# A change to a kernel

A Trainium2 kernel in raw Bass. Each change is traced through the code before it is run; then its result is given, and at the end why.

## The inputs

From the reference program:

~~~python
kernel_name = 'mk_adaln_d2_jaxref_r8_3e0628'
~~~

The reference program's inputs, by name, type and shape:

~~~text
L0_attn_x: float32 [8, 512, 128]
L0_attn_w: float32 [128]
L0_attn_u: float32 [128]
L0_attn_time_mix_k: float32 [1, 1, 128]
L0_attn_time_mix_v: float32 [1, 1, 128]
L0_attn_time_mix_r: float32 [1, 1, 128]
L0_attn_Wk: float32 [128, 128]
L0_attn_Wv: float32 [128, 128]
L0_attn_Wr: float32 [128, 128]
L0_attn_Wo: float32 [128, 128]
L0_ffn_weight: float32 [128, 128]
L0_ffn_bias: float32 [128]
L0_c: float32 [8, 128]
L0_wmod: float32 [128, 768]
L1_attn_w_cq: float32 [128, 96]
L1_attn_g_qnorm: float32 [96]
L1_attn_w_dq_nope: float32 [96, 512]
L1_attn_w_dq_rope: float32 [96, 1024]
L1_attn_w_ckv: float32 [128, 32]
L1_attn_g_kvnorm: float32 [32]
L1_attn_w_dk_nope: float32 [32, 512]
L1_attn_w_dv: float32 [32, 512]
L1_attn_w_krope: float32 [128, 64]
L1_attn_w_imp: float32 [128, 1]
L1_attn_w_selk: float32 [128, 1536]
L1_attn_w_selv: float32 [128, 512]
L1_attn_w_wink: float32 [128, 1536]
L1_attn_w_winv: float32 [128, 512]
L1_attn_w_gate: float32 [128, 3]
L1_attn_w_proj: float32 [512, 128]
L1_ffn_wf: float32 [128, 128]
L1_ffn_uf: float32 [128, 128]
L1_ffn_bf: float32 [128]
L1_ffn_wi: float32 [128, 128]
L1_ffn_ui: float32 [128, 128]
L1_ffn_bi: float32 [128]
L1_ffn_wc: float32 [128, 128]
L1_ffn_uc: float32 [128, 128]
L1_ffn_bc: float32 [128]
L1_ffn_wo: float32 [128, 128]
L1_ffn_uo: float32 [128, 128]
L1_ffn_bo: float32 [128]
L1_ffn_in_c: float32 [128]
L1_c: float32 [8, 128]
L1_wmod: float32 [128, 768]
~~~

## The kernel

This version passes the check below. Parts that the changes do not touch are left out, as marked.

~~~python
from contextlib import ExitStack
import concourse.bass as bass
import numpy as np
from concourse import mybir
ALU = mybir.AluOpType
ACT = mybir.ActivationFunctionType
F32 = mybir.dt.float32
BF16 = mybir.dt.bfloat16
FP16 = mybir.dt.float16
FP8 = mybir.dt.float8e4
AX_X = mybir.AxisListType.X
ds = bass.ds
P = 128
B, T = 8, 512
NT = T // P
HEADS, NOPE, ROPE, VH = 16, 32, 64, 32
HALF = ROPE // 2
QD = NOPE + ROPE
HG = P // NOPE
NG = HEADS // HG
QL, KVL = 96, 32
KEEP = 32
MXB = 32
LN_EPS, RMS_EPS = 1e-5, 1e-6
MASKED = -1e30
FP6_TO_FP8 = 1.0 / 64
WIDE = [("c", 2 * B), ("vecs", 10), ("ident", P), ("wkT", P), ("wvT", P), ("wrT", P), ("woT", P), ("ffn", P),
        ("cqkv", QL + KVL), ("kr", ROPE), ("krsw", ROPE), ("gate", 3), ("imp", 1),
        ("selk", 3 * NG * P), ("selv", HEADS * VH), ("wink", 3 * NG * P), ("winv", HEADS * VH), ("proj", NG * P),
        ("wfT", P), ("ufT", P), ("wiT", P), ("uiT", P), ("wcT", P), ("ucT", P), ("wo2T", P), ("uoT", P),
        ("cos", T), ("sin", T), ("mask", P), ("iota", KEEP)]
WIDE_AT, _at = {}, 0
for _name, _n in WIDE:
    WIDE_AT[_name] = (_at, _n)
    _at += _n
WIDE_N = _at
VECS = ["w", "u", "tmk", "tmv", "tmr", "bf", "bi", "bc", "bo", "in_c"]
DQ_N = 3 * NG * P
KV_N = 2 * HEADS * VH
LAT_N = DQ_N + 1
TILES = (3, 1, 0, 2)
def units(groups):
    return [(q, h, a, t) for q in range(groups) for a in range(2) for h in range(HG) for t in TILES]
def scores_at(a, t):
    return KEEP if a == 0 and t < NT - 1 else 0
GU = len(units(1))
GR = GU // NT
T_LAG, L_LAG, V_LAG = 2, 3, 5
PROJ = ["x1q", "x2q", "nq", "x1k", "x2k", "nk3", "nk1", "vw", "vl"]
READER = {"op": "dve", "ks": "dve"}
def group_tasks(q, g, last=False, first=False):
# ... lines 52 to 58 left out
    if g == 2 and not last:
        steps["op"] = 11
        proj = (1, 2, 4, 7, 8, 13, 14, 16, 17)
        extra = [(20, "cqkv"), (23, "kr"), (25, "krsw"), (27, "sel"), (28, "ks"), (30, "nqT")]
    if g == 3 and not last:
        steps["op"] = 11
# ... lines 65 to 73 left out
START = [(n, name, 0) for n, name in enumerate(["cqkv", "kr", "krsw", "sel", "ks", "nqT", "vs"] + PROJ)]
FIRST = group_tasks(0, 0, first=True)
FULL = sum([group_tasks(q, (q + 1) % NG) for q in range(NG)], [])
TAIL = ["ocT", "op", "z4T", "gf", "gi", "gc"]
LAST = sum([group_tasks(q, q + 1, last=True) for q in range(NG - 1)], []) + \
    [(10 ** 6 + n, name, NG - 2 if n < 2 else 0) for n, name in enumerate(TAIL)]
def readers(tasks, who):
    return sum(READER.get(name, "act") == who for _, name, _ in tasks)
# ... lines 82 to 85 left out
        before = [] if tasks is START else START if tasks is FIRST else START + FIRST
# ... lines 87 to 99 left out
    def filled(self, name, k=0):
        return self.filled0 + (self.index[name, k] + 1)
    def read(self, name, k=0):
        n = self.index[name, k]
        who = READER.get(name, "act")
        return (self.act0 if who == "act" else self.dve0) + readers(self.tasks[:n + 1], who)
    def at(self, step, who=None):
        for s, name, k in self.tasks:
            if s == step and (who is None or READER.get(name, "act") == who):
                return name, k
        return None
    def g(self, k):
        return (self.g0 + k) % NG
    def col(self, s):
        return s - s % NT + self.units[s][3]
class Steps:
    def __init__(self, eng, sem):
        self.eng, self.sem, self.base, self.n, self.total = eng, sem, 0, 0, 0
    def loop(self, i, per_turn):
        self.base, self.n, self.per = self.total + i * per_turn, 0, per_turn
    def end_loop(self, turns):
        assert self.n == self.per, f"{self.sem}: {self.n} steps in a turn, not {self.per}"
        self.total += turns * self.per
        self.base, self.n = self.total, 0
    def end_part(self):
        self.total += self.n
        self.base, self.n = self.total, 0
    def __call__(self, ins):
        self.n += 1
        ins.then_inc(self.sem, 1)
        return self.n
    def settle(self, n=None):
        self.eng.wait_ge(self.sem, self.base + (self.n if n is None else n))
def build(nc, wide_d, mods_d, lat_d, row_d, x_d, out_d):
    with ExitStack() as ctx:
        def sb(name, shape, dt=F32):
            return ctx.enter_context(nc.sbuf_tensor(name, shape, dt))
        def sem(name):
            return ctx.enter_context(nc.semaphore(name))
        bank = [ctx.enter_context(nc.psum_tensor(f"bank{n}", [P, 512], F32)) for n in range(8)]
        W = sb("W", [P, WIDE_N])
        def w(name, lo=0, n=None):
            at, size = WIDE_AT[name]
            return W[:, at + lo:at + lo + (size - lo if n is None else n)]
        def vec(name):
            return w("vecs", VECS.index(name), 1)
        LW = sb("LW", [P, LAT_N])
        X = sb("X", [P, B * T])
        HT = sb("HT", [P, B * T])
        garow1 = sb("garow1", [P, B, P])
        modc = sb("modc", [P, 12, B])
        stat1 = sb("stat1", [P, B * NT, 2])
# ... lines 152 to 158 left out
        gtc = sb("gtc", [P, 2, 3])
        impd = sb("impd", [P, B, B])
        identB = sb("identB", [P, P], BF16)
        maskB = sb("maskB", [P, P], BF16)
        ones_row = sb("ones_row", [1, P])
        one = sb("one", [P, 1])
        ARENA_N = 32960
        arena = sb("arena", [P, ARENA_N])
        class Carve:
            def __init__(self):
                self.at = 0
            def __call__(self, *shape):
                n = int(np.prod(shape))
                got = arena[:, self.at:self.at + n]
                self.at += n
                assert self.at <= ARENA_N, self.at
                if len(shape) > 1:
                    names = "abcd"[:len(shape)]
                    sizes = {x: s for x, s in zip(names, shape)}
                    got = got.rearrange(f"p ({' '.join(names)}) -> p {' '.join(names)}", **sizes)
                return got
        cv = Carve()
        wmod = cv(2, 6 * P)
        modrow = cv(B, 4, P)
        brow = cv(B, P)
        bias0 = cv(P)
# ... lines 185 to 218 left out
        V = [[cv(NT * HG * 3 * VH // 2).bitcast(BF16).rearrange("p (t h n v) -> p (t h) n v", t=NT, h=HG, n=3)
# ... lines 220 to 235 left out
        KS = cv(NG, HG, KEEP)
# ... lines 237 to 250 left out
        cv = Carve()
        ho = cv(2, T)
        hg = cv(2, T)
        ob = cv(B, NT, P)
        sm = [0]
        def few(*shape):
            n = int(np.prod(shape))
            got = small[:, sm[0]:sm[0] + n]
            sm[0] += n
            assert sm[0] <= 256
            if len(shape) == 2:
                got = got.rearrange("p (a b) -> p a b", b=shape[1])
            return got
        st6, mv, rstd = few(NT, 6), few(NT, 2), few(NT)
        st6a, mva, rstda = few(NT, 6), few(NT, 2), few(NT)
        vpe = few(NT)
        mxs = few(NT, P // MXB)
        mxi = few(NT, P // MXB)
        mxo = few(NT, P // MXB)
        ss = few(2, NT)
        rr = few(2, NT)
        nm2 = few(16)
        l2 = few(16)
        c2 = few(16)
        lr = few(NT)
        gmx = few(B)
        gsm = few(B)
        m8 = few(8)
        nwn = cst[:, 0:1]
        wn = cst[:, 1:2]
        hbf = cst[:, 2:3]
        hbi = cst[:, 3:4]
        mhalf = cst[:, 4:12]
        s_mods = sem("mods_loaded")
        s_wide = sem("weights_loaded")
        s_x = sem("x_loaded")
        s_dve = sem("dve_steps")
        s_act = sem("act_steps")
        s_pool = sem("pool_steps")
        s_set = sem("pool_setup_done")
        s_all = sem("layer0_done")
        s_tc = sem("silu_tanh")
        s_silu = sem("silu_ready")
        s_modc = sem("modc_in_psum")
        s_modcr = sem("modc_read")
        s_rows = sem("modrow_in_psum")
        s_rowsa = sem("modrow_read_by_act")
        s_rowsd = sem("garow_read_by_dve")
        s_ew = sem("exp_w")
        s_wd = sem("wd_ready")
        s_wdT = sem("wdT_in_psum")
        s_setup = sem("dve_setup_done")
        s_var = sem("variance_ready")
        s_rstd = sem("rstd_ready")
        s_z = sem("z_ready")
        s_zT = sem("zT_in_psum")
        s_h = sem("h_ready")
        s_mix = sem("mixed_ready")
        s_k = sem("k_in_psum")
        s_v = sem("v_in_psum")
        s_r = sem("r_in_psum")
        s_arg = sem("exponents_ready")
        s_exp = sem("exps_ready")
        s_tr = sem("tanh_r_ready")
        s_rw = sem("rwkv_ready")
        s_wog = sem("gated_wo_ready")
        s_y = sem("attn0_in_psum")
        s_xd = sem("xd_ready")
        s_xdT = sem("xdT_in_psum")
        s_xdTr = sem("xdT_read")
        s_ffn = sem("ffn0_in_psum")
# ... lines 322 to 355 left out
        s_ga = sem("shared_bank_read_by_act")
        s_gd = sem("shared_bank_read_by_dve")
        s_ksc = sem("selected_keys_in_group_buffer")
        s_s2 = sem("selected_scores_ready")
        s_s2m = sem("selected_scores_shifted")
        s_p2 = sem("selected_probs_ready")
        s_p2n = sem("selected_probs_normed")
        s_vp = sem("values_in_psum")
        s_vh = sem("values_high_ready")
        s_vr = sem("values_rest_ready")
        s_vs = sem("values_split")
        s_z4 = sem("z4_ready")
        s_z4T = sem("z4T_in_psum")
        s_h4 = sem("h4_ready")
        s_c = sem("cell_ready")
        s_gp = sem("gates_in_psum")
        s_gt = sem("gates_ready")
        s_op = sem("out_in_psum")
        s_ho = sem("out_tanh_ready")
        s_hg = sem("out_gated")
        s_oT = sem("outT_in_psum")
        s_ob = sem("out_rows_ready")
        s_st = sem("stored")
        block = ctx.enter_context(nc.Block())
        @block.sync
        def _(sp):
            c_at = WIDE_AT["ident"][0] + P
            sp.dma_start(W[:, 0:c_at], wide_d[:, 0:c_at]).then_inc(s_mods, 16)
            sp.dma_start(wmod, mods_d.rearrange("p (l n) -> p l n", l=2)).then_inc(s_mods, 16)
            mid = WIDE_AT["cqkv"][0]
            sp.dma_start(W[:, c_at:mid], wide_d[:, c_at:mid]).then_inc(s_wide, 16)
            sp.dma_start(bias0[0:1], row_d).then_inc(s_wide, 16)
            xv = x_d.rearrange("b (j p) c -> p b j c", p=P)
            for b in range(B):
                sp.dma_start(X[:, b * T:(b + 1) * T].rearrange("p (j c) -> p j c", c=P), xv[:, b]).then_inc(s_x, 16)
            sp.dma_start(W[:, mid:], wide_d[:, mid:]).then_inc(s_wide, 16)
            sp.dma_start(LW[:], lat_d).then_inc(s_wide, 16)
            def lay(stage, dst, part, moved):
                for j in range(HG):
                    sp.dma_start(dst[part * NOPE:(part + 1) * NOPE, j, :],
                                 stage[j * NOPE:(j + 1) * NOPE, :]).then_inc(moved, 16)
            def lay_group(turn, k, shared=None):
                par, p = turn.g(k) % 2, turn.p0 + k
                sp.wait_ge(s_rope, p * 2 + 1)
                lay(stX1, Qb[:, par], 1, s_lx)
                lay(stX2, Qb[:, par], 2, s_lx)
                if shared is not None:
                    sp.wait_ge(s_krA, shared * (16 * HG) + 16 * HG)
                    for j in range(HG):
                        sp.dma_start(Kb[0][NOPE:QD, 1, j, KEEP:], Kb[0][NOPE:QD, 0, j, KEEP:]).then_inc(s_krB, 16)
                sp.wait_ge(s_ga, turn.read("nq", k))
                lay(stN, Qb[:, par], 0, s_ln)
                sp.wait_ge(s_rope, p * 2 + 2)
                lay(stX1, Kb[1][:, par], 1, s_lx)
                lay(stX2, Kb[1][:, par], 2, s_lx)
                sp.wait_ge(s_ga, turn.read("nk1", k))
                lay(stM, Kb[1][:, par], 0, s_lk)
                lay(stN, Kb[0][:, par, :, KEEP:], 0, s_ln)
            def lay_selected():
                for part in range(3):
                    for j in range(HG):
                        sp.dma_start(KS[part * NOPE:(part + 1) * NOPE, :, j, :],
                                     ksp[j * NOPE:(j + 1) * NOPE, part]).then_inc(s_ksm, 16)
            def lay_shared(b):
                sp.wait_ge(s_kr, b + 1)
                for j in range(HG):
                    sp.dma_start(Kb[0][NOPE:QD, 0, j, KEEP:], stX1[0:ROPE]).then_inc(s_krA, 16)
            sp.wait_ge(s_ksd, 1)
            lay_selected()
            lay_shared(0)
            lay_group(Turn(START), 0)
            lay_group(Turn(FIRST), 1, shared=0)
            with sp.Fori(0, B - 1) as i:
                turn = Turn(FULL, i)
                lay_group(turn, 1)
                lay_group(turn, 2)
                sp.wait_ge(s_ksd, i + 2)
                lay_selected()
                lay_shared(i + 1)
# ... lines 435 to 439 left out
            o_v = out_d.rearrange("b (j p) c -> p b j c", p=P)
            with sp.Fori(0, B // 2) as i:
                for e in range(2):
                    sp.wait_ge(s_ob, i * 2 + e + 1)
                    sp.dma_start(o_v[:, ds(i * 2 + e, 1)].rearrange("p b j c -> p (b j) c"), ob[:, ds(i * 2 + e, 1)].rearrange("p b j c -> p (b j) c")).then_inc(s_st, 16)
            sp.wait_ge(s_st, 16 * B)
        @block.gpsimd
        def _(pool):
            step = Steps(pool, s_pool)
            pool.memset(mhalf, -0.5)
            pool.memset(cells[:], 0.0)
            for n, eps in enumerate((LN_EPS, QL * RMS_EPS, KVL * RMS_EPS)):
                pool.memset(epsc[:, n], eps)
            pool.memset(ones_row[:], 1.0)
# ... lines 454 to 457 left out
            pool.memset(bb[:, 0:1], 0.0)
            pool.memset(impd[:], 0.0)
            pool.memset(ones8[0:B], 1.0).then_inc(s_set, 1)
            pool.wait_ge(s_set, 1)
            def deviation(count, var, out):
                if not (isinstance(count, int) and count == 1):
                    pool.wait_ge(s_rstd, count - 1)
                pool.wait_ge(s_var, count)
                step(pool.tensor_tensor(vpe, var[:, :, 1], epsc[:, 0], ALU.add))
                step.settle()
                pool.tensor_tensor(out, vpe, mhalf[:, 0:NT], ALU.pow).then_inc(s_rstd, 1)
            def gate_wo(b):
                return pool.tensor_tensor(wog, w("woT"), modrow[:, ds(b, 1), 0].rearrange("p a c -> p (a c)"), ALU.mult)
            def gate_ffn(b):
                return pool.tensor_tensor(wdg, wdT, modrow[:, ds(b, 1), 3].rearrange("p a c -> p (a c)"), ALU.mult)
            pool.wait_ge(s_setup, 1)
            deviation(1, mva, rstda)
# ... lines 475 to 508 left out
            def shared_key(turn, moved):
                pool.wait_ge(s_ga, turn.read("krsw"))
                step(pool.tensor_tensor(rt[0:ROPE, 2], rt[0:ROPE, 0], w("cos")[0:ROPE], ALU.mult))
                step(pool.tensor_tensor(rt[0:ROPE, 3], rt[0:ROPE, 1], w("sin")[0:ROPE], ALU.mult))
                step.settle()
                if moved is not None:
                    pool.wait_ge(s_lx, moved * (16 * 4 * HG))
                pool.tensor_tensor(stX1[0:ROPE], rt[0:ROPE, 2], rt[0:ROPE, 3], ALU.add).then_inc(s_kr, 1)
                pool.wait_ge(s_kr, turn.nb + 1)
            def rms(turn):
                pool.wait_ge(s_ga, turn.read("cqkv"))
                step(pool.tensor_tensor(rr, ss, epsc[:, 1:3], ALU.add))
                step.settle()
                pool.tensor_tensor(rr, rr, mhalf.rearrange("p (a j) -> p a j", a=2), ALU.pow).then_inc(s_rr, 1)
            def gate_proj(b):
                for g in range(NG):
                    gate_row = garow1[:, ds(b, 1)].rearrange("p a c -> p (a c)")
                    made = pool.tensor_tensor(projg[:, g], w("proj", g * P, P), gate_row, ALU.mult)
                made.then_inc(s_projg, 1)
            ones_hv = one[:].rearrange("p (h v) -> p h v", h=1).to_broadcast([P, NT * HG, VH])
            def split_values(turn, k):
                for n, name in ((0, "vw"), (1, "vl")):
# ... lines 531 to 541 left out
            def norm_out(b):
                pool.wait_ge(s_var, b + (3 * B + 1))
                step(pool.tensor_tensor(vpe, mv[:, :, 1], epsc[:, 0], ALU.add))
                step.settle()
                pool.tensor_tensor(rstd, vpe, mhalf[:, 0:NT], ALU.pow).then_inc(s_rstd, 1)
# ... lines 547 to 559 left out
            with pool.Fori(0, B - 1) as i:
                step.loop(i, STEPS_POOL_C)
                turn = Turn(FULL, i)
                rope(turn, "q", 1)
                rope(turn, "k", 1)
                split_values(turn, 1)
                rope(turn, "q", 2)
                rope(turn, "k", 2)
                pool.wait_ge(s_g, turn.filled("vw", 2))
                pool.tensor_tensor(hTc, HT[:, ds(i * T + T, T)], one[:].to_broadcast([P, T]), ALU.mult).then_inc(s_hTc, 1)
                split_values(turn, 2)
                rms(turn)
                shared_key(turn, turn.p0 + 3)
                rope(turn, "q", 3)
                rope(turn, "k", 3)
                split_values(turn, 3)
                rope(turn, "q", 4)
                rope(turn, "k", 4)
                norm_out(i)
                pool.wait_ge(s_g, turn.filled("op", NG - 2))
                gate_proj(i + 1)
                split_values(turn, 4)
            step.end_loop(B - 1)
            turn = Turn(LAST, B - 1)
            rope(turn, "q", 1)
            rope(turn, "k", 1)
            split_values(turn, 1)
            rope(turn, "q", 2)
            rope(turn, "k", 2)
            split_values(turn, 2)
            norm_out(B - 1)
        @block.scalar
        def _(act):
            A = act.activation
            act.wait_ge(s_mods, 32)
            A(silt, w("c"), ACT.Tanh, scale=0.5).then_inc(s_tc, 1)
            act.wait_ge(s_wide, 64)
            A(nwn, vec("w"), ACT.Exp).then_inc(s_ew, 1)
            for b in range(B):
                act.wait_ge(s_rows, b + 1)
                A(modrow[:, b].rearrange("p a c -> p (a c)"), bank[1 + b % 2][:], ACT.Copy).then_inc(s_rowsa, 1)
            act.wait_ge(s_setup, 1)
            def mix_input(b):
                act.wait_ge(s_zT, b + 1)
                A(hA[:, 1:T + 1], bank[0][:], ACT.Identity, bias=modc[:, 0, ds(b, 1)],
                  scale=modc[:, 1, ds(b, 1)]).then_inc(s_h, 1)
            def receptance(b):
                act.wait_ge(s_r, b + 1)
                A(tr, bank[3][:], ACT.Tanh, scale=0.5).then_inc(s_tr, 1)
            def exponentials(b):
                act.wait_ge(s_arg, b + 1)
                A(ex[:, 0:2], ex[:, 0:2], ACT.Exp)
                A(ex[:, 2:4], ex[:, 2:4], ACT.Exp, scale=-1.0).then_inc(s_exp, 1)
            def ffn_input(b):
                act.wait_ge(s_xdT, b + 1)
                A(xdT, bank[5][:], ACT.Copy).then_inc(s_xdTr, 1)
            def attention_input(b):
                act.wait_ge(s_z3T, b + 1)
                A(HT[:, ds(b * T, T)], bank[7][:], ACT.Identity, bias=modc[:, 6, ds(b, 1)],
                  scale=modc[:, 7, ds(b, 1)], accum_out=hsum[:, ds(b, 1)]).then_inc(s_h3, 1)
            mix_input(0)
            receptance(0)
            exponentials(0)
            with act.Fori(0, B - 1) as i:
                mix_input(i + 1)
                receptance(i + 1)
                ffn_input(i)
                exponentials(i + 1)
                attention_input(i)
            ffn_input(B - 1)
            attention_input(B - 1)
            act.wait_ge(s_gs, 1)
            A(gates[:], gates[:], ACT.Exp, scale=1.0 / T).then_inc(s_ge, 1)
            act.wait_ge(s_mid, 1)
            def positive(sem_, value):
                if not (isinstance(value, int) and value == 0):
                    act.wait_ge(sem_, value)
            def read(turn, name, k):
                act.wait_ge(s_g, turn.filled(name, k))
                G, p, g = bank[7], turn.p0 + k, turn.g(k)
                if name in ("kr", "krsw"):
                    if not turn.tasks is START:
                        act.wait_ge(s_rope, (turn.p0 + 3) * 2)
                    last = A(rt[0:ROPE, name == "krsw"], G[0:ROPE], ACT.Copy)
                elif name[0] == "x":
                    positive(s_rope, p * 2 + (name[2] == "k"))
# ... lines 646 to 657 left out
                elif name == "sel":
                    last = A(sel4, G[:, 0:KEEP].rearrange("p (a k) -> p a k", a=1).to_broadcast([P, HG, KEEP]), ACT.Identity,
                             bias=modc[:, 6, ds(turn.nb, 1)], scale=modc[:, 7, ds(turn.nb, 1)])
                elif name == "cqkv":
# ... lines 662 to 664 left out
                    for j in range(NT):
                        for a, (lo, hi) in enumerate(((0, QL), (QL, P))):
                            at = slice(j * P + lo, j * P + hi)
                            last = A(latT[:, at], G[:, at], ACT.Square, accum_out=ss[:, a, j:j + 1])
# ... lines 669 to 689 left out
            def selected_keys(turn, k):
                if turn.g(k) == 0:
                    act.wait_ge(s_ksm, turn.nb * (16 * 3 * HG) + 16 * 3 * HG)
                A(Kb[0][0:QD, turn.g(k) % 2, :, 0:KEEP], KS[0:QD, turn.g(k)], ACT.Copy).then_inc(s_ksc, 1)
            def attend(turn):
                n_units, u0 = len(turn.units), turn.u0
# ... lines 696 to 748 left out
        def _(v):
            step = Steps(v, s_dve)
            TS, TT, STT, CP = v.tensor_scalar, v.tensor_tensor, v.scalar_tensor_tensor, v.tensor_copy
            def relay():
                step.settle()
                CP(cells[:, 1:2], cells[:, 0:1])
            def stats(src, part=st6, out=mv):
                for j in range(NT):
                    last = v.bn_stats(part[:, j], src(j))
                step(last)
                relay()
                for j in range(NT):
                    last = v.bn_aggr(out[:, j], part[:, j])
                last.then_inc(s_var, 1)
            def quantise(src, out, codes, nb):
                blocks = src.rearrange("p (n m) -> p n m", m=MXB)
                step(v.tensor_reduce(mxs_(nb), blocks, AX_X, ALU.max, apply_absolute_value=True))
                step.settle()
                step(TS(mxs_(nb), mxs_(nb), 1.0 / 7.5, 1e-30, ALU.mult, ALU.max))
                step.settle()
                step(v.reciprocal(mxi_(nb), mxs_(nb)))
                step(TS(mxo_(nb), mxs_(nb), 1.0 / FP6_TO_FP8, None, ALU.mult))
                step.settle()
                step(TS(mxi_(nb), mxi_(nb), FP6_TO_FP8, None, ALU.mult))
                relay()
                codes = codes.rearrange("p (n m) -> p n m", m=MXB)
                step(TT(codes, blocks, mxi_(nb, 1).to_broadcast([P, nb, MXB]), ALU.mult, saturate=False))
                relay()
                return TT(out.rearrange("p (n m) -> p n m", m=MXB), codes, mxo_(nb, 1).to_broadcast([P, nb, MXB]), ALU.mult)
            def view(x):
                def f(n, one=0):
                    flat = x.rearrange("p a b -> p (a b)")[:, 0:n]
                    return flat.rearrange("p (n o) -> p n o", o=1) if one else flat
                return f
            mxs_, mxi_, mxo_ = view(mxs), view(mxi), view(mxo)
            def gate_fix(x, ta, tb):
                step(TS(ta, x, 0.0, 2.0, ALU.is_ge, ALU.mult))
                step(STT(tb, x, -1.0, x, ALU.mult, ALU.max))
                step.settle()
                step(TS(tb, tb, 0.25, None, ALU.max))
                step.settle()
                step(STT(x, ta, -1.0, tb, ALU.add, ALU.mult))
            v.wait_ge(s_tc, 1)
            step(STT(silt, silt, 1.0, w("c"), ALU.add, ALU.mult))
            step.settle()
            TS(silu, silt, 0.5, None, ALU.mult).then_inc(s_silu, 1)
            v.wait_ge(s_wide, 64)
            v.wait_ge(s_set, 1)
            step(TS(w("woT"), w("woT"), 0.5, None, ALU.mult))
            step(TS(LW[0:QL, 0:DQ_N], LW[0:QL, 0:DQ_N], LW[0:QL, DQ_N:LAT_N], (QL / QD) ** 0.5, ALU.mult, ALU.mult))
            step(TS(LW[QL:P, 0:KV_N], LW[QL:P, 0:KV_N], LW[QL:P, DQ_N:LAT_N], float(KVL) ** 0.5, ALU.mult, ALU.mult))
            step(TS(w("kr"), w("kr"), 1.0 / HEADS, None, ALU.mult))
            step(TS(w("krsw", 0, HALF), w("krsw", 0, HALF), -1.0 / HEADS, None, ALU.mult))
            step(TS(w("krsw", HALF, HALF), w("krsw", HALF, HALF), 1.0 / HEADS, None, ALU.mult))
            step(CP(impd[:].rearrange("p a b -> p (a b)")[:, 0:B * B:B + 1], w("imp").to_broadcast([P, B])))
            step(CP(identB[:], w("ident")))
            step(CP(maskB[:], w("mask")))
            step(TS(hbf, vec("bf"), 0.5, None, ALU.mult))
            step(TS(hbi, vec("bi"), 0.5, None, ALU.mult))
            v.wait_ge(s_ew, 1)
            step(TS(wn, nwn, -1.0, None, ALU.mult))
            v.wait_ge(s_modc, 1)
            step(CP(modc[:].rearrange("p a b -> p (a b)"), bank[0][:, 0:12 * B]))
            step.settle()
            for n in (1, 4, 7, 10):
                step(TS(modc[:, n], modc[:, n], 1.0, None, ALU.add))
            gate_fix(modc[:, 11], gmx, gsm)
            quantise(w("ffn"), xd[:, 0], q8[:, 0:P], P // MXB).then_inc(s_wd, 1)
            for b in range(B):
                v.wait_ge(s_rows, b + 1)
                CP(garow1[:, b], bank[3 + b % 2][:, 0:P]).then_inc(s_rowsd, 1)
            v.wait_ge(s_wdT, 1)
            step(CP(wdT, bank[5][:, 0:P]))
            v.wait_ge(s_rowsa, B)
            v.wait_ge(s_rowsd, B)
            ta, tb = ex[:, 0:2].rearrange("p a b -> p (a b)"), ex[:, 2:4].rearrange("p a b -> p (a b)")
            ta, tb = (y.rearrange("p (b c) -> p b c", b=B) for y in (ta, tb))
            for x in (modrow[:, :, 0], modrow[:, :, 3], garow1[:]):
                gate_fix(x, ta, tb)
                step.settle()
            step(TS(modrow[:, :, 2], modrow[:, :, 2], 1.0, None, ALU.add))
            step(TT(brow[0:1], modrow[0:1, :, 3], bias0[0:1].rearrange("p (a c) -> p a c", a=1).to_broadcast([1, B, P]),
                    ALU.mult))
            step.settle()
            v.engine_nop().then_inc(s_setup, 4) if False else TS(gsm, gmx, 1.0, None, ALU.mult).then_inc(s_setup, 1)
            step.end_part()
            v.wait_ge(s_x, 16 * B)
            def tile(b, j):
                return X[:, ds(b * T + j * P, P)]
            def normed(dst, src, mean, dev):
                for j in range(NT):
                    last = TS(dst[:, j], src(j), mean[:, j, 0:1], dev[:, j:j + 1], ALU.subtract, ALU.mult)
                return last
            def norm_mix(b):
                stats(lambda j: tile(b, j), st6a, mva)
            def normed_mix(b, count):
                v.wait_ge(s_rstd, count)
                normed(z, lambda j: tile(b, j), mva, rstda).then_inc(s_z, 1)
            def mixes(b):
                v.wait_ge(s_h, b + 1)
                step(TT(shift, hA[:, 1:T + 1], hA[:, 0:T], ALU.subtract))
                step.settle()
                for n, name in enumerate(("tmk", "tmv", "tmr")):
                    STT(mix[:, n], shift, vec(name), hA[:, 0:T], ALU.mult, ALU.add).then_inc(s_mix, 1)
            def maxima(b):
                v.wait_ge(s_k, b + 1)
                step(v.tensor_tensor_scan(pp[:, 1:T + 1], wn.to_broadcast([P, T]), bank[1][:], -1e38, ALU.add, ALU.max))
                step.settle()
                step(TT(qd, bank[1][:], pp[:, 0:T], ALU.subtract))
                step.settle()
                TS(ex[:, 0], qd, vec("u"), 0.0, ALU.add, ALU.min)
                TS(ex[:, 1], qd, wn, 0.0, ALU.subtract, ALU.min)
                TS(ex[:, 2], qd, vec("u"), 0.0, ALU.add, ALU.max)
                TS(ex[:, 3], qd, wn, 0.0, ALU.subtract, ALU.max).then_inc(s_arg, 1)
            def wkv(b):
                v.wait_ge(s_exp, b + 1)
                v.wait_ge(s_v, b + 1)
                step(TT(ev, ex[:, 1], bank[2][:], ALU.mult))
                step(TT(num, ex[:, 0], bank[2][:], ALU.mult))
                step(v.tensor_tensor_scan(bb[:, 1:T + 1], ex[:, 3], ex[:, 1], 0.0, ALU.mult, ALU.add))
                step.settle()
                step(v.tensor_tensor_scan(aa[:, 1:T + 1], ex[:, 3], ev, 0.0, ALU.mult, ALU.add))
                step.settle()
                step(TT(den, ex[:, 2], bb[:, 0:T], ALU.mult))
                step(TT(num2, ex[:, 2], aa[:, 0:T], ALU.mult))
                step.settle()
                step(TT(den, den, ex[:, 0], ALU.add))
                step(TT(num, num, num2, ALU.add))
                step.settle()
                step(v.reciprocal(den, den))
                step.settle()
                step(TT(num, num, den, ALU.mult))
                step.settle()
                v.wait_ge(s_tr, b + 1)
                STT(rw, tr, 1.0, num, ALU.add, ALU.mult).then_inc(s_rw, 1)
            def norm_ffn(b):
                v.wait_ge(s_y, b + 1)
                step(TT(x1.rearrange("p a c -> p (a c)"), X[:, ds(b * T, T)], bank[4][:], ALU.add))
                step.settle()
                stats(lambda j: x1[:, j])
            def modulated_ffn(b, count):
                v.wait_ge(s_rstd, count)
                step(normed(h2, lambda j: x1[:, j], mv, rstd))
                step.settle()
                step(TT(h2, h2, modrow[:, ds(b, 1), 2].to_broadcast([P, NT, P]), ALU.mult))
                step.settle()
                step(TT(h2, h2, modrow[:, ds(b, 1), 1].to_broadcast([P, NT, P]), ALU.add))
                step.settle()
            def quantised_ffn():
                quantise(h2.rearrange("p a c -> p (a c)"), xd.rearrange("p a c -> p (a c)"), q8, NT * P // MXB).then_inc(s_xd, 1)
            def norm_attention(b):
                v.wait_ge(s_ffn, b + 1)
                step(TT(X[:, ds(b * T, T)], x1.rearrange("p a c -> p (a c)"), bank[6][:], ALU.add))
                relay()
                stats(lambda j: tile(b, j))
            def normed_attention(b, count):
                v.wait_ge(s_rstd, count)
                normed(z3, lambda j: tile(b, j), mv, rstd).then_inc(s_z3, 1)
                step(CP(stat1[:, ds(b * NT, NT), 0], mv[:, :, 0]))
                step(CP(stat1[:, ds(b * NT, NT), 1], rstd))
            norm_mix(0)
            normed_mix(0, 1)
            mixes(0)
            maxima(0)
            wkv(0)
            step.end_part()
            with v.Fori(0, B - 1) as i:
                step.loop(i, STEPS_A)
                norm_mix(i + 1)
                norm_ffn(i)
                normed_mix(i + 1, i * 3 + 2)
                modulated_ffn(i, i * 3 + 3)
                mixes(i + 1)
                quantised_ffn()
                maxima(i + 1)
                norm_attention(i)
                wkv(i + 1)
                normed_attention(i, i * 3 + 4)
            step.end_loop(B - 1)
            norm_ffn(B - 1)
            modulated_ffn(B - 1, 3 * B - 1)
            quantised_ffn()
            norm_attention(B - 1)
            normed_attention(B - 1, 3 * B)
            step.settle()
            step.end_part()
            v.wait_ge(s_sc, 1)
            step(CP(sc8[0:B], bank[0][0:B]))
            step(CP(scw[0:B], bank[0][0:B]))
            step.settle()
            for n in range(KEEP // 8):
                step(v.max(m8[0:B], scw[0:B]))
                step.settle()
                step(v.match_replace(scw[0:B], m8[0:B], scw[0:B], -3e38))
                step.settle()
            step(TT(scr[0:B], sc8[0:B], scw[0:B], ALU.not_equal))
            step.settle()
            step(v.tensor_tensor_scan(rnk[0:B], ones8[0:B], scr[0:B], 0.0, ALU.mult, ALU.add))
            step.settle()
            TT(rnk[0:B], rnk[0:B], scr[0:B], ALU.mult).then_inc(s_rank, 1)
            v.wait_ge(s_gl, 1)
            step(CP(gates[:].rearrange("p b n -> p (b n)"), bank[1][:, 0:3 * B]))
            step.settle()
            step(v.tensor_reduce(gmx, gates[:], AX_X, ALU.max))
            step.settle()
            TT(gates[:], gates[:], gmx.rearrange("p (b o) -> p b o", o=1).to_broadcast([P, B, 3]), ALU.subtract).then_inc(s_gs, 1)
            v.wait_ge(s_ge, 1)
            step(v.tensor_reduce(gsm, gates[:], AX_X, ALU.add))
            step.settle()
            step(v.reciprocal(gsm, gsm))
            step.settle()
            step(TT(gates[:], gates[:], gsm.rearrange("p (b o) -> p b o", o=1).to_broadcast([P, B, 3]), ALU.mult))
            v.wait_ge(s_rankT, 1)
            step(CP(rankT[:].rearrange("p j b -> p (j b)"), bank[2][:, 0:NT * B]))
            step.settle()
            v.wait_ge(s_h3, B)
            v.wait_ge(s_pool, 3 * B)
            TS(gmx, gsm, 1.0, None, ALU.mult).then_inc(s_mid, 1)
            step.end_part()
            def tokens(b, j):
                return TS(zc[:, j], X[:, ds(b * T + j * P, P)], stat1[:, ds(b * NT + j, 1), 0],
                          stat1[:, ds(b * NT + j, 1), 1], ALU.subtract, ALU.mult)
            def pick(b, j):
                return TS(onehot[:, j], w("iota"), rankT[:, j, ds(b, 1)], None, ALU.is_equal)
            def read(turn, name, k):
                v.wait_ge(s_g, turn.filled(name, k))
                G = bank[7]
                if name == "op":
                    TT(X[:, ds(turn.b * T, T)], X[:, ds(turn.b * T, T)], G[:], ALU.add).then_inc(s_gd, 1)
                else:
                    kp = G[:, 0:3 * NG * KEEP].rearrange("p (a g k) -> p a g k", a=3, g=NG)
                    cosk = w("cos", 0, KEEP).rearrange("p (o k) -> p o k", o=1).to_broadcast([P, NG, KEEP])
                    sink = w("sin", 0, KEEP).rearrange("p (o k) -> p o k", o=1).to_broadcast([P, NG, KEEP])
                    step(TT(ksp[:, 1], kp[:, 1], cosk, ALU.mult))
                    step(TT(kst, kp[:, 2], sink, ALU.mult))
# ... lines 984 to 987 left out
                    step(TT(kst, kp[:, 2], cosk, ALU.mult))
                    CP(ksp[:, 0], kp[:, 0]).then_inc(s_gd, 1)
                    step.settle()
                    TT(ksp[:, 2], ksp[:, 2], kst, ALU.add).then_inc(s_ksd, 1)
            def norm_latents(b):
                v.wait_ge(s_rr, b + 1)
                rb = rr.rearrange("p a (j o) -> p a j o", o=1)
                TT(lat[:, :, 0:QL], lat[:, :, 0:QL], rb[:, 0].to_broadcast([P, NT, QL]), ALU.mult)
                TT(lat[:, :, QL:P], lat[:, :, QL:P], rb[:, 1].to_broadcast([P, NT, KVL]), ALU.mult).then_inc(s_nq, 1)
            def normed_out(b):
                v.wait_ge(s_rstd, b + (3 * B + 1))
                v.wait_ge(s_ksm, (b + 1 if isinstance(b, int) else b + 2) * (16 * 3 * HG))
                for j in range(NT):
                    made = TS(z4[:, j], X[:, ds(b * T + j * P, P)], mv[:, j, 0:1], rstd[:, j:j + 1], ALU.subtract, ALU.mult)
                made.then_inc(s_z4, 1)
            def cell_forget(turn):
                v.wait_ge(s_ga, turn.read("gc"))
                step(STT(gf, gf, 1.0, c_st, ALU.add, ALU.mult))
            def cell_input():
                return step(STT(gi, gi, 1.0, gg, ALU.add, ALU.mult))
            def cell_sum(before):
                step.settle(before)
                return step(TT(gf, gf, gi, ALU.add))
            def cell_new(before):
                step.settle(before)
                TS(c_st, gf, 0.5, None, ALU.mult).then_inc(s_c, 1)
            def attend(turn):
                n_units, u0, r0, p0 = len(turn.units), turn.u0, turn.r0, turn.p0
                mark = {}
                def gate_of(q, a):
                    return gtc[:, int(turn.first or q == NG - 1), a:a + 1]
                p2v = p2.rearrange("p (n k) -> p n k", k=KEEP)
                def selected_shifted(q):
                    v.wait_ge(s_s2, p0 + (q + 1))
                    step(v.tensor_reduce(nm2, p2v, AX_X, ALU.max, negate=True))
                    step.settle()
                    TT(p2v, p2v, nm2.rearrange("p (n o) -> p n o", o=1).to_broadcast([P, 16, KEEP]), ALU.add).then_inc(s_s2m, 1)
                def selected_sums(q):
                    v.wait_ge(s_p2, p0 + (q + 1))
                    mark["l2"] = step(v.tensor_reduce(l2, p2v, AX_X, ALU.add))
                def selected_inverse():
                    step.settle(mark["l2"])
                    mark["l2"] = step(v.reciprocal(l2, l2))
                def selected_normed(q):
                    step.settle(mark["l2"])
                    STT(p2v, p2v, gate_of(q, 1), l2.rearrange("p (n o) -> p n o", o=1).to_broadcast([P, 16, KEEP]),
                        ALU.mult, ALU.mult).then_inc(s_p2n, 1)
                def row_sum(r):
                    v.wait_ge(s_pv, u0 + NT * (r + 1))
                    step.settle(mark.get("row", 0))
                    mark["lr"] = step(v.reciprocal(lr, lsum[:, r * NT:(r + 1) * NT]))
                    parts = bank[5 + r % 2][:, 0:NT * 3 * VH].rearrange("p (t n v) -> p t v n", t=NT, n=3)
                    v.tensor_reduce(red, parts, AX_X, ALU.add).then_inc(s_red, 1)
                def row_normed(r):
                    q, h, a, _ = turn.units[r * NT]
                    step.settle(max(mark["lr"], mark.get("tmp", 0)))
                    v.wait_ge(s_red, r0 + (r + 1))
                    if h == 0 and a == 0 and not turn.first:
                        v.wait_ge(s_g, turn.filled("ocT", q - 1))
                    lb = lr.rearrange("p (t o) -> p t o", o=1).to_broadcast([P, NT, VH])
                    mark["row"] = step(STT(tmp if a else oc[:, :, h], red, gate_of(q, 2 * a), lb, ALU.mult, ALU.mult))
                def row_added(r):
                    q, h, a, _ = turn.units[r * NT]
                    if a == 0:
                        return
                    step.settle(mark["row"])
                    mark["tmp"] = step(TT(oc[:, :, h], oc[:, :, h], tmp, ALU.add))
                    if h == HG - 1:
                        step.settle()
                        v.wait_ge(s_ga, turn.read("o2", q))
                        TT(oc, oc, o2, ALU.add).then_inc(s_comb, 1)
                        v.wait_ge(s_comb, p0 + (q + 1))
                for s in range(n_units + V_LAG + 3):
# ... lines 1061 to 1100 left out
                    if g == 0 and not turn.first:
                        if at == 0:
                            step(CP(gtc[:, 1], gates[:, ds(turn.nb, 1)].rearrange("p b n -> p (b n)")))
                        if at == 13:
                            v.wait_ge(s_gd, turn.read("op", q - 1))
                            CP(cells[:, 1:2], cells[:, 0:1])
                            stats(lambda j: X[:, ds(turn.b * T + j * P, P)])
                        if at == 16:
# ... lines 1109 to 1124 left out
            norm_latents(0)
            step(CP(gtc[:, 1], gates[:, 0]))
            TS(c_st, vec("in_c").to_broadcast([P, T]), 1.0, None, ALU.mult).then_inc(s_c, 1)
            step.settle()
            attend(Turn(FIRST))
            step.end_part()
            with v.Fori(0, B - 1) as i:
                step.loop(i, STEPS_C)
                step(CP(gtc[:, 0], gates[:, ds(i, 1)].rearrange("p b n -> p (b n)")))
                attend(Turn(FULL, i))
            step.end_loop(B - 1)
            step(CP(gtc[:, 0], gates[:, B - 1]))
            turn = Turn(LAST, B - 1)
            attend(turn)
            read(turn, "op", NG - 2)
            v.wait_ge(s_gd, turn.read("op", NG - 2))
            CP(cells[:, 1:2], cells[:, 0:1])
            stats(lambda j: X[:, ds((B - 1) * T + j * P, P)])
            normed_out(B - 1)
# ... lines 1144 to 1154 left out
        def _(pe):
            MM = pe.matmul
            ident = w("ident")
            pe.wait_ge(s_silu, 1)
            for l in range(2):
# ... lines 1160 to 1163 left out
            for b in range(B):
                if b >= 2:
                    pe.wait_ge(s_rowsa, b - 1)
                    pe.wait_ge(s_rowsd, b - 1)
                MM(bank[1 + b % 2][:], silu[:, b:b + 1].to_broadcast([P, P]), wmod[:, 0, 2 * P:6 * P], start=True, stop=True)
                MM(bank[3 + b % 2][:, 0:P], silu[:, B + b:B + b + 1].to_broadcast([P, P]), wmod[:, 1, 2 * P:3 * P],
                   start=True, stop=True).then_inc(s_rows, 1)
            pe.wait_ge(s_wd, 1)
            pe.transpose(bank[5][:, 0:P], xd[:, 0], ident).then_inc(s_wdT, 1)
            pe.wait_ge(s_setup, 1)
            def turn(dst, src):
                for j in range(NT):
                    last = pe.transpose(dst[:, j * P:(j + 1) * P], src[:, j], ident)
                return last
            def project_mixes(b):
                pe.wait_ge(s_z, b + 1)
                turn(bank[0], z).then_inc(s_zT, 1)
                for n, (name, s_out) in enumerate((("wkT", s_k), ("wvT", s_v), ("wrT", s_r))):
                    pe.wait_ge(s_mix, b * 3 + n + 1)
                    MM(bank[1 + n][:], w(name), mix[:, n], start=True, stop=True).then_inc(s_out, 1)
            def project_out(b):
                pe.wait_ge(s_rw, b + 1)
                pe.wait_ge(s_wog, b + 1)
                for j in range(NT):
                    last = MM(bank[4][:, j * P:(j + 1) * P], rw[:, j * P:(j + 1) * P], wog, start=True, stop=True)
                last.then_inc(s_y, 1)
            def ffn(b):
                pe.wait_ge(s_xd, b + 1)
                turn(bank[5], xd).then_inc(s_xdT, 1)
                MM(bank[6][:].rearrange("p (j c) -> p j c", c=P), ones_row[:],
                   brow[0:1, ds(b, 1)].to_broadcast([1, NT, P]), start=True, stop=False)
                pe.wait_ge(s_xdTr, b + 1)
                pe.wait_ge(s_wog, b + 2)
                for j in range(NT):
                    last = MM(bank[6][:, j * P:(j + 1) * P], xdT[:, j * P:(j + 1) * P], wdg, start=False, stop=(j == NT - 1))
                last.then_inc(s_ffn, 1)
            def turn_attention(b):
                pe.wait_ge(s_z3, b + 1)
                turn(bank[7], z3).then_inc(s_z3T, 1)
# ... lines 1203 to 1212 left out
            for b in range(B):
                last = MM(bank[0][0:B], impd[:, b], HT[:, b * T:(b + 1) * T], start=(b == 0), stop=(b == B - 1))
            last.then_inc(s_sc, 1)
            for b in range(B):
                last = MM(bank[1][:, 3 * b:3 * b + 3], hsum[:, b:b + 1].to_broadcast([P, P]), w("gate"), start=True, stop=True)
            last.then_inc(s_gl, 1)
            pe.wait_ge(s_rank, 1)
            for j in range(NT):
                last = pe.transpose(bank[2][:, j * B:(j + 1) * B], rnk[0:B, j * P:(j + 1) * P], ident[0:B, 0:B])
            last.then_inc(s_rankT, 1)
            pe.wait_ge(s_mid, 1)
            def project(dst, name, g):
                if name == "nk1":
                    return MM(dst[:], LW[QL:P, g * P:(g + 1) * P], latT[QL:P], start=True, stop=True)
                part = {"n": 0, "1": 1, "2": 2}[name[0] if name[0] == "n" else name[1]]
                col = (part * NG + g) * P
                if name.endswith("q"):
                    return MM(dst[:], LW[0:QL, col:col + P], latT[0:QL], start=True, stop=True)
                return MM(dst[:], w("wink", col, P), hTc, start=True, stop=True)
            def fill(turn, name, k):
# ... lines 1233 to 1239 left out
                G, g, p = bank[7], turn.g(k), turn.p0 + k
                if name in ("kr", "krsw"):
                    last = MM(G[0:ROPE], w(name), hTc, start=True, stop=True)
                elif name == "sel":
# ... lines 1244 to 1262 left out
                elif name == "vl":
                    for t in range(NT):
                        last = MM(G[:, t * P:(t + 1) * P], latT[QL:P, t * P:(t + 1) * P],
                                  LW[QL:P, HEADS * VH + g * P:HEADS * VH + (g + 1) * P], start=True, stop=True)
                elif name == "p2T":
                    pe.wait_ge(s_p2n, p + 1)
# ... lines 1269 to 1292 left out
            def attend(turn):
                n_units, u0, p0 = len(turn.units), turn.u0, turn.p0
                for s in range(n_units + V_LAG):
                    if s < n_units:
# ... lines 1297 to 1310 left out
                        skip = 0 if lo or a else KEEP
                        query = lambda t: Qb[0:QD, g % 2, h, t * P:(t + 1) * P]
                        if lo and t == 0:
                            MM(bank[s % 3][:, lo + n:lo + n + KEEP], query(NT - 1), Kb[0][0:QD, g % 2, h, 0:KEEP],
                               start=True, stop=True)
                        MM(bank[s % 3][:, 0:lo + n], query(t), Kb[a][0:QD, g % 2, h, skip:skip + lo + n],
                           start=True, stop=False)
                        MM(bank[s % 3][:, lo + t * P:lo + n], identB[:], maskB[:], start=False, stop=True).then_inc(s_qk, 1)
                    k = s - V_LAG
                    if 0 <= k < n_units:
# ... lines 1321 to 1334 left out
                    if 0 <= k < n_units:
# ... lines 1336 to 1339 left out
                        for c in range(t + 1):
                            last = pe.transpose(bank[3 + k % 2][:, c * P:(c + 1) * P], Pb[:, k % 4, c * P:(c + 1) * P], ident)
                        last.then_inc(s_pT, 1)
                    task = turn.at(s)
# ... lines 1344 to 1356 left out
            with pe.Fori(0, B // 2) as i:
# ... lines 1358 to 1360 left out
                for e in range(2):
                    pe.wait_ge(s_hg, i * 2 + e + 1)
                    for j in range(NT):
                        last = pe.transpose(bank[2 + e][:, j * P:(j + 1) * P], hg[:, e, j * P:(j + 1) * P], ident)
                    last.then_inc(s_oT, 1)
STEPS_A, STEPS_C, STEPS_POOL_A, STEPS_POOL_C = 29, 103, 3, 68
def _wide(d):
    f = np.ascontiguousarray
    group = lambda m, part: [m.reshape(m.shape[0], HEADS, QD)[:, g * HG:(g + 1) * HG, part].reshape(m.shape[0], P)
                             for g in range(NG)]
    parts = [slice(0, NOPE), slice(NOPE, NOPE + HALF), slice(NOPE + HALF, QD)]
    keys = lambda m: [x for part in parts for x in group(m, part)]
    kr = d["L1_attn_w_krope"]
    k = np.arange(0, ROPE, 2, dtype=np.float32) / np.float32(ROPE)
    angle = np.outer(np.arange(T, dtype=np.float32), np.float32(1.0) / np.power(np.float32(10000.0), k)).astype(np.float32)
    cos = np.tile(np.cos(angle).T, (HG, 1)).astype(np.float32)
    sin = np.tile(np.sin(angle).T, (HG, 1)).astype(np.float32)
    mask = np.where(np.arange(P)[None, :] > np.arange(P)[:, None], MASKED, 0.0).astype(np.float32)
    cols = [d["L0_c"].T, d["L1_c"].T]
    cols += [d[n].reshape(P, 1) for n in ("L0_attn_w", "L0_attn_u", "L0_attn_time_mix_k", "L0_attn_time_mix_v",
# ... lines 1381 to 1383 left out
    cols += [d[n].T for n in ("L0_attn_Wk", "L0_attn_Wv", "L0_attn_Wr", "L0_attn_Wo")]
    cols += [d["L0_ffn_weight"], d["L1_attn_w_cq"], d["L1_attn_w_ckv"], kr, kr[:, HALF:], kr[:, :HALF],
             d["L1_attn_w_gate"], d["L1_attn_w_imp"]]
    cols += keys(d["L1_attn_w_selk"]) + [d["L1_attn_w_selv"]] + keys(d["L1_attn_w_wink"]) + [d["L1_attn_w_winv"]]
# ... lines 1388 to 1390 left out
    cols += [cos, sin, mask, np.tile(np.arange(1, KEEP + 1, dtype=np.float32), (P, 1))]
    return f(np.concatenate(cols, axis=1))
def _latent(d):
    rope = d["L1_attn_w_dq_rope"].reshape(QL, HEADS, ROPE)
    top = [d["L1_attn_w_dq_nope"], rope[:, :, :HALF].reshape(QL, NG * P), rope[:, :, HALF:].reshape(QL, NG * P),
           d["L1_attn_g_qnorm"].reshape(QL, 1)]
    low = [d["L1_attn_w_dk_nope"], d["L1_attn_w_dv"], np.zeros((KVL, DQ_N - KV_N), np.float32),
           d["L1_attn_g_kvnorm"].reshape(KVL, 1)]
    return np.ascontiguousarray(np.concatenate([np.concatenate(top, axis=1), np.concatenate(low, axis=1)]))
def kernel(**inputs):
# ... lines 1401 to 1411 left out
    args = [nc.dram_tensor(n, a.shape, mybir.dt.from_np(a.dtype), kind="ExternalInput").ap() for n, a in arrays.items()]
    out = nc.dram_tensor("out", (B, T, P), F32, kind="ExternalOutput").ap()
# ... lines 1414 to 1416 left out
~~~

## The check

Each version is built for the chip and then run in the instruction-level simulator with its race detector on. The run must end, and the outputs must be finite and agree with the reference within bounds. A version can fail by a data race, a semaphore race, a deadlock, NaN or inf, wrong values, a read of memory that it has not written, or a refusal by the build. The simulator fills memory that was never written with NaN and refuses most reads of bytes that still belong to an earlier tile.

## Change 1, to the kernel above

~~~diff
--- before.py
+++ after.py
@@ -283,6 +283,7 @@
         mhalf = cst[:, 4:12]
         s_mods = sem("mods_loaded")
         s_wide = sem("weights_loaded")
+        s_late = sem("attention_weights_loaded")
         s_x = sem("x_loaded")
         s_dve = sem("dve_steps")
         s_act = sem("act_steps")
@@ -388,8 +389,8 @@
             xv = x_d.rearrange("b (j p) c -> p b j c", p=P)
             for b in range(B):
                 sp.dma_start(X[:, b * T:(b + 1) * T].rearrange("p (j c) -> p j c", c=P), xv[:, b]).then_inc(s_x, 16)
-            sp.dma_start(W[:, mid:], wide_d[:, mid:]).then_inc(s_wide, 16)
-            sp.dma_start(LW[:], lat_d).then_inc(s_wide, 16)
+            sp.dma_start(W[:, mid:], wide_d[:, mid:]).then_inc(s_late, 16)
+            sp.dma_start(LW[:], lat_d).then_inc(s_late, 16)
             def lay(stage, dst, part, moved):
                 for j in range(HG):
                     sp.dma_start(dst[part * NOPE:(part + 1) * NOPE, j, :],
@@ -593,7 +594,7 @@
             A = act.activation
             act.wait_ge(s_mods, 32)
             A(silt, w("c"), ACT.Tanh, scale=0.5).then_inc(s_tc, 1)
-            act.wait_ge(s_wide, 64)
+            act.wait_ge(s_wide, 32)
             A(nwn, vec("w"), ACT.Exp).then_inc(s_ew, 1)
             for b in range(B):
                 act.wait_ge(s_rows, b + 1)
@@ -792,17 +793,9 @@
             step(STT(silt, silt, 1.0, w("c"), ALU.add, ALU.mult))
             step.settle()
             TS(silu, silt, 0.5, None, ALU.mult).then_inc(s_silu, 1)
-            v.wait_ge(s_wide, 64)
+            v.wait_ge(s_wide, 32)
             v.wait_ge(s_set, 1)
             step(TS(w("woT"), w("woT"), 0.5, None, ALU.mult))
-            step(TS(LW[0:QL, 0:DQ_N], LW[0:QL, 0:DQ_N], LW[0:QL, DQ_N:LAT_N], (QL / QD) ** 0.5, ALU.mult, ALU.mult))
-            step(TS(LW[QL:P, 0:KV_N], LW[QL:P, 0:KV_N], LW[QL:P, DQ_N:LAT_N], float(KVL) ** 0.5, ALU.mult, ALU.mult))
-            step(TS(w("kr"), w("kr"), 1.0 / HEADS, None, ALU.mult))
-            step(TS(w("krsw", 0, HALF), w("krsw", 0, HALF), -1.0 / HEADS, None, ALU.mult))
-            step(TS(w("krsw", HALF, HALF), w("krsw", HALF, HALF), 1.0 / HEADS, None, ALU.mult))
-            step(CP(impd[:].rearrange("p a b -> p (a b)")[:, 0:B * B:B + 1], w("imp").to_broadcast([P, B])))
-            step(CP(identB[:], w("ident")))
-            step(CP(maskB[:], w("mask")))
             step(TS(hbf, vec("bf"), 0.5, None, ALU.mult))
             step(TS(hbi, vec("bi"), 0.5, None, ALU.mult))
             v.wait_ge(s_ew, 1)
@@ -823,7 +816,7 @@
             v.wait_ge(s_rowsd, B)
             ta, tb = ex[:, 0:2].rearrange("p a b -> p (a b)"), ex[:, 2:4].rearrange("p a b -> p (a b)")
             ta, tb = (y.rearrange("p (b c) -> p b c", b=B) for y in (ta, tb))
-            for x in (modrow[:, :, 0], modrow[:, :, 3], garow1[:]):
+            for x in (modrow[:, :, 0], modrow[:, :, 3]):
                 gate_fix(x, ta, tb)
                 step.settle()
             step(TS(modrow[:, :, 2], modrow[:, :, 2], 1.0, None, ALU.add))
@@ -911,6 +904,8 @@
             mixes(0)
             maxima(0)
             wkv(0)
+            v.wait_ge(s_late, 32)
+            step(CP(impd[:].rearrange("p a b -> p (a b)")[:, 0:B * B:B + 1], w("imp").to_broadcast([P, B])))
             step.end_part()
             with v.Fori(0, B - 1) as i:
                 step.loop(i, STEPS_A)
@@ -932,6 +927,14 @@
             normed_attention(B - 1, 3 * B)
             step.settle()
             step.end_part()
+            gate_fix(garow1[:], ta, tb)
+            step(TS(LW[0:QL, 0:DQ_N], LW[0:QL, 0:DQ_N], LW[0:QL, DQ_N:LAT_N], (QL / QD) ** 0.5, ALU.mult, ALU.mult))
+            step(TS(LW[QL:P, 0:KV_N], LW[QL:P, 0:KV_N], LW[QL:P, DQ_N:LAT_N], float(KVL) ** 0.5, ALU.mult, ALU.mult))
+            step(TS(w("kr"), w("kr"), 1.0 / HEADS, None, ALU.mult))
+            step(TS(w("krsw", 0, HALF), w("krsw", 0, HALF), -1.0 / HEADS, None, ALU.mult))
+            step(TS(w("krsw", HALF, HALF), w("krsw", HALF, HALF), 1.0 / HEADS, None, ALU.mult))
+            step(CP(identB[:], w("ident")))
+            step(CP(maskB[:], w("mask")))
             v.wait_ge(s_sc, 1)
             step(CP(sc8[0:B], bank[0][0:B]))
             step(CP(scw[0:B], bank[0][0:B]))
~~~

### Trace

1. The hunks, in order.
- A semaphore `s_late` is added.
- On `sp`, the loads of `W[:, mid:]` and `LW` now increment `s_late` by 16 each, not `s_wide`.
- On `act`, the wait before `A(nwn, vec("w"), ACT.Exp)` becomes `s_wide >= 32`.
- On `v`, the setup wait becomes `s_wide >= 32`. The scalings of `LW`, `kr` and `krsw`, the `impd` copy, and the `identB` and `maskB` copies leave setup.
- The setup gate loop drops `garow1`.
- After `wkv(0)`, `v` waits for `s_late >= 32` and writes the diagonal of `impd`.
- After layer 0, `v` runs `gate_fix(garow1[:], ta, tb)`, the five scalings, `identB` and `maskB`, before `v.wait_ge(s_sc, 1)`.

2. DMA counts. `s_wide` now gets 16 from `W[:, c_at:mid]` and 16 from `bias0[0:1]`, 32 in total. `s_late` gets 16 + 16 = 32. Each wait asks for its semaphore's whole total, so no partial completion of one DMA can stand in for another. The Trainium skill's DMA page says only the full increment means that all data landed, and that completion is not FIFO per issuing engine. That warning does not apply to waits on the full total. An old wait for 64 would hang: the two printed ones are both changed.

3. What is available at `s_wide >= 32`? `mid = WIDE_AT["cqkv"][0]`, and `WIDE` puts `c, vecs, ident, wkT, wvT, wrT, woT, ffn` before it. The first DMA covers `c`, `vecs` and `ident` under `s_mods`; the second covers `wkT` to `ffn`. Setup on `v` still reads `woT`, `vec("bf")`, `vec("bi")`, `w("ffn")` and `bias0`. All are in the completed loads. `act` reads `vec("w")`, which `act.wait_ge(s_mods, 32)` covers. `v` has `vecs` through `s_tc`, which `act` increments after its `s_mods` wait.

4. Does layer 0 touch columns past `mid` or `LW`? The printed PE bodies read `wkT`, `wvT`, `wrT`, `wog`, `wdg`, `brow` and `ident`. The Pool gates read `woT` and `wdT`. `mixes` and `maxima` read `tmk`, `tmv`, `tmr`, `u` and `wn`. None is late data. Lines 475 to 508 and 1203 to 1212 are left out and are not guessed at.

5. `impd`. Pool zeroes it, then increments `s_set` on the following memset of `ones8`; `v.wait_ge(s_set, 1)` still stands in setup, long before the moved copy. The source `w("imp")` is late data, and `v.wait_ge(s_late, 32)` is directly in front. The reader is `MM(bank[0][0:B], impd[:, b], ...)` on PE. Previously `s_setup` ordered it; what does now? The copy is a counted step before `step.end_part()`. The loop begins with `norm_mix(i + 1)`, whose `stats` calls `relay()`, hence `step.settle()` at base plus n; base includes the copy. The increments of `s_z3` in `normed_attention` come after that settle. PE's `turn_attention` waits for `s_z3 >= b + 1`, so the PE read is ordered after the completed copy.

6. `w("gate")` is read by PE after layer 0 with no direct wait on `s_late`. The same chain gives it: `v` waited for `s_late >= 32`, later incremented `s_z3`, and PE waited for `s_z3`. The load is complete by then.

7. Step counts. Setup loses the removed steps and `gate_fix`'s three for `garow1` in Python as well as at run time, because `step` counts both. The `impd` step falls before `end_part` and not inside the loop, so `STEPS_A = 29` still matches its body. The moved block adds 3 + 5 + 2 = 10 steps to the middle part, which ends in `step.end_part()` after `s_mid`; the loop with `STEPS_C = 103` takes its base from `total`. No printed wait outside `v` names `s_dve`. `v.wait_ge(s_pool, 3 * B)` concerns Pool's own steps, which do not change.

8. Scratch for the moved `gate_fix`. `ta` and `tb` are still the views of `ex[:, 0:2]` and `ex[:, 2:4]`; no later assignment at that level replaces them. Each is 2 * 512 = 1024 columns, seen as [P, 8, 128], equal to `garow1`. Who last used `ex`? `act` wrote it in `exponentials(7)`, incrementing `s_exp` to 8; `wkv(7)` waited for `s_exp >= 8`. Its DVE reads are counted steps, settled before `s_rw`, and a further `step.settle()` stands right after `normed_attention(B - 1, 3 * B)`. No other engine has an outstanding access to `ex`.

9. Could the attention buffers carved over the same arena be written meanwhile? Printed `act` and `pe` enter attention after `wait_ge(s_mid, 1)`. `s_mid` is incremented after the moved block. PE's work before that writes banks 0, 1 and 2, and `act` exponentiates `gates`, an ordinary tensor. `sc8` and `scw` are written by `v` itself, after seven intervening instructions; their placement is left out. The second settle of `gate_fix` has already completed both earlier writes to `tb`.

10. Inside `gate_fix(garow1[:])`, the write of `ta` and first write of `tb` are settled, `tb` is maxed and settled, then `x` is written. No read-after-write is open. `garow1` was filled under `s_rowsd`, and `v.wait_ge(s_rowsd, B)` remains in setup. Values match the earlier placement, since nothing printed writes `garow1` between.

11. Who reads `garow1` next? `gate_proj` on Pool, printed for `i + 1` in the attention loop, after `s_g` fills that follow PE's `s_mid` wait. The call for image 0 must be in lines 547 to 559, left out; whether a wait on `s_mid` precedes it cannot be seen. This is the residual risk, together with Pool's first reads of `cos` and `sin` there.

12. `LW`, `kr`, `krsw`, `identB`, `maskB`. Their printed readers are PE's `project`, `fill` and `attend`, all after `pe.wait_ge(s_mid, 1)`. Before the `s_mid` increment, `v` settles many times, the last after the `rankT` copy, so every moved write has completed. `LW[0:QL, DQ_N:LAT_N]` is not overwritten: the first scaling stops at `DQ_N`, and the second at `KV_N`. Each scaling runs once, outside any Fori.

13. Legality. The moved instructions keep their operands, partitions and dtypes, touch only SBUF and stay on DVE. The moved block therefore cannot meet PE's write of `bank[0]`; the first PSUM read follows `v.wait_ge(s_sc, 1)`. No buffer is added, only one semaphore.

14. Could the new wait deadlock? The `s_late` DMAs are issued by `sp` after the `X` loads, with no wait in front of them. The count arrives unconditionally.

15. Weighing: no printed access is left unordered and no count goes wrong. The riskiest new access is PE's read of `impd` and `w("gate")` without a setup wait; `pe.wait_ge(s_z3, b + 1)` closes it through DVE's settles. For `garow1` and the moved weights, the printed closure is `s_mid`, with Pool's first `gate_proj` unseen. The forecast is a pass.

Verdict before the run: it passes the check (chance of passing: 88 in 100).

### Result

The version passed the check.

## Why change 1 passed

A near version failed with a semaphore race:

~~~text
SemaphoreRace: Activation (I-1148) waits for semaphore $101 weights_loaded >= 32, which can be met by SP (I-54) (incremented it to 16), SP (I-55) (incremented it to 32) and also by SP (I-64) (incremented it to 48), SP (I-65) (incremented it to 64): on hardware the wait may pass after either.
~~~

From that version to this one:

~~~diff
--- before.py
+++ after.py
@@ -284,4 +284,5 @@
         s_mods = sem("mods_loaded")
         s_wide = sem("weights_loaded")
+        s_late = sem("attention_weights_loaded")
         s_x = sem("x_loaded")
         s_dve = sem("dve_steps")
@@ -389,6 +390,6 @@
             for b in range(B):
                 sp.dma_start(X[:, b * T:(b + 1) * T].rearrange("p (j c) -> p j c", c=P), xv[:, b]).then_inc(s_x, 16)
-            sp.dma_start(W[:, mid:], wide_d[:, mid:]).then_inc(s_wide, 16)
-            sp.dma_start(LW[:], lat_d).then_inc(s_wide, 16)
+            sp.dma_start(W[:, mid:], wide_d[:, mid:]).then_inc(s_late, 16)
+            sp.dma_start(LW[:], lat_d).then_inc(s_late, 16)
             def lay(stage, dst, part, moved):
                 for j in range(HG):
@@ -904,5 +905,5 @@
             maxima(0)
             wkv(0)
-            v.wait_ge(s_wide, 64)
+            v.wait_ge(s_late, 32)
             step(CP(impd[:].rearrange("p a b -> p (a b)")[:, 0:B * B:B + 1], w("imp").to_broadcast([P, B])))
             step.end_part()
~~~

The easiest thing to break was the lowered wait `act.wait_ge(s_wide, 32)`, with `v.wait_ge(s_wide, 32)` on the Vector side. It is sound only if every increment of `s_wide` beyond those of the two early loads, `W[:, c_at:mid]` and `bias0[0:1]`, each adding 16, is ordered after the wait or after theirs; here there is no other. The lines that keep this true are the loads of `W[:, mid:]` and `LW[:]` ending in `.then_inc(s_late, 16)`.

In the near version those two loads still incremented `s_wide`, and Vector waited later for 64. The message says that Activation's wait for 32 can be met by SP I-54 and I-55, and also by I-64 and I-65. `sp` waits for nothing between the four, so all can be in flight together.

The rule comes from the message: a wait must not be reachable by increments that it does not count and that are ordered neither after it nor after those that it counts. The Trainium skill's DMA page gives the reason: engines finish independently, so a later DMA's early completions can fill a shared count. In the earlier passing kernel, waiting for 64, the full total, protected the same increments.

The moved work holds too. `v.wait_ge(s_late, 32)` precedes the `impd` copy, `s_z3` carries that to PE, and `s_mid` covers PE's printed reads of the weights prepared late. The chip was not run.

The trace in hindsight. The forecast was right. Step 2 decided it: each semaphore totals 32, and each wait asks for the whole total. Step 15 names `impd` and `w("gate")` as riskiest, while the near version's run shows the fault at the shared load semaphore, which step 2 had closed.

Step 7 is false in "`gate_fix`'s three": it has four `step` calls. "3 + 5 + 2 = 10" should be 4 + 5 + 2 = 11. The base is counted by the code itself, so the conclusion stands.

Steps 4 and 11 rested partly on left-out lines. The pass settles, for the simulator, the doubt over Pool's first `gate_proj` and its `cos` and `sin` reads.

To carry over. When a wait on a semaphore shared by several DMAs is lowered to cover only the early loads, check that the later loads, if they are ordered neither after the wait nor after the early loads' increments, increment another semaphore, so that each wait asks for the full total.
